# A change to a kernel

A Trainium2 kernel in raw Bass. Each change is traced through the code before it is run; then its result is given, and at the end why.

## The inputs

From the reference program:

~~~python
kernel_name = 'mk_gnn_resnorm_d1_gnn_r64_f66c49'
_drawn_inputs = setup_inputs
def setup_inputs(seed: int=0):
    np.random.seed(seed)
    _w = jnp.asarray
    def _rec_inputs():
        import jax
        import jax.numpy as jnp
        _gk = jax.random.key(seed)
        x = -0.000202 + 1 * jax.random.normal(jax.random.fold_in(_gk, 1), (100000, 128), jnp.float32)
        src = jax.random.randint(jax.random.fold_in(_gk, 2), (25000,), 0, 100000, jnp.int32)
        dst = jax.random.randint(jax.random.fold_in(_gk, 3), (25000,), 0, 100000, jnp.int32)
        _o = jnp.argsort(dst, stable=True)
        src = src[_o]
        dst = dst[_o]
        return (x, src, dst)
    x, src, dst = _rec_inputs()
    def _L0_gnn_setup():
        import jax, jax.numpy as jnp
        import numpy as np
        N_NODES = 50000
        N_EDGES = 12500
        H = 128
        T = 2
        key = jax.random.key(seed)
        ks = jax.random.split(key, 8)
        s = 0.05
        return {'h': jax.random.normal(ks[0], (N_NODES, H), jnp.float32), 'edges': jax.random.randint(ks[1], (N_EDGES, 2), 0, N_NODES, jnp.int64), 'W_msg': jax.random.normal(ks[2], (T, 2 * H, 2 * H), jnp.float32) * s, 'b_msg': jax.random.normal(ks[3], (T, 2 * H), jnp.float32) * s, 'W_ih': jax.random.normal(ks[4], (T, 3 * H, 2 * H), jnp.float32) * s, 'W_hh': jax.random.normal(ks[5], (T, 3 * H, H), jnp.float32) * s, 'b_ih': jax.random.normal(ks[6], (T, 3 * H), jnp.float32) * s, 'b_hh': jax.random.normal(ks[7], (T, 3 * H), jnp.float32) * s}
    _L0_gnn_all = _L0_gnn_setup()
    _L0_gnn_in = {k: v for k, v in _L0_gnn_all.items() if k in ('W_msg', 'b_msg', 'W_ih', 'W_hh', 'b_ih', 'b_hh')}
    del _L0_gnn_all
    return {'x': x, 'src': src, 'dst': dst, 'L0_gnn_W_msg': _L0_gnn_in['W_msg'], 'L0_gnn_b_msg': _L0_gnn_in['b_msg'], 'L0_gnn_W_ih': _L0_gnn_in['W_ih'], 'L0_gnn_W_hh': _L0_gnn_in['W_hh'], 'L0_gnn_b_ih': _L0_gnn_in['b_ih'], 'L0_gnn_b_hh': _L0_gnn_in['b_hh']}
def setup_inputs(seed=0):
    import zlib
    import numpy as np
    out = dict(_drawn_inputs(seed))
    spreads = {}
    factors = {'L0_gnn_b_msg': 6.613, 'L0_gnn_b_ih': 5.745, 'L0_gnn_b_hh': 8.0}
    for name, (base, spread) in spreads.items():
        noise = np.random.default_rng([zlib.crc32(name.encode()), seed]).standard_normal(out[name].shape)
        drawn = base * np.exp(spread * noise) if base else spread * noise
        out[name] = jnp.asarray(drawn.astype(out[name].dtype))
    for name, factor in factors.items():
        out[name] = (out[name] * factor).astype(out[name].dtype)
    return out
~~~

## The kernel

This version passes the check below. Parts that the changes do not touch are left out, as marked.

~~~python
from contextlib import ExitStack
import concourse.bass as bass
from concourse import mybir
P = 128
TILES = 4
SLOTS = P * TILES
RING = 4
SUB = 8
LN_RING = 8
QUAD = 4
UNIT = 3
UNITS_1 = 24
OUT_LAG = 8
EARLY = 2
AHEAD = 5
MORE = 3
FIRST = 1
GROUPS = 3
BR = (GROUPS - 1) * 32 + 6
SKIP = float(1 << 20)
EPS = 1e-5
ROUND = float(3 << 22)
# ... lines 23 to 27 left out
ALU = mybir.AluOpType
ACT = mybir.ActivationFunctionType
def build(nc, x, src, dst, W_msg, b_msg, W_ih, W_hh, b_ih, b_hh, out):
    N, H = x.shape
    E = src.shape[0]
    assert H == P and W_msg.shape[0] == 2
    NB = -(-E // SLOTS)
    NT = NB * TILES
    EP = NB * SLOTS
    LAST = NB - 1
    FULL, REM = divmod(E, P)
    C1 = NT - P
    assert FULL == NT - 1 and 1 < REM < P - 1 and 0 < C1 < P and N < (1 << 17)
    SUBS = -(-N // (P * SUB))
    TAIL_P = (N - (SUBS - 1) * P * SUB) // SUB
    assert SUBS == 2 * NB and (SUBS - 1) * P * SUB + TAIL_P * SUB == N and 0 < TAIL_P < P
    QUADS = SUBS // QUAD
    LISTS = 10
    assert FULL - P > 16 and (FULL - P) % 16 and C1 // 32 * 32 <= (FULL - P) // 16 * 16
    assert SUBS - QUADS * QUAD == 2 and LAST % 2 == 0
    ROOT_STEPS = 12
    GUESS = float(0x5f3759df - (1 << 30) - (1 << 22))
    GROUP_STEP = [q * (NB + MORE) // QUADS - 1 for q in range(QUADS + 1)]
    STAT_STEP = [GROUP_STEP[s // QUAD] + s % QUAD // 2 for s in range(SUBS)]
    APPLY_STEP = [STAT_STEP[s] + (2 if s < QUADS * QUAD else 1) for s in range(SUBS)]
    assert EARLY == sum(g < 0 for g in STAT_STEP) and min(b - a for a, b in zip(GROUP_STEP, GROUP_STEP[1:])) >= 2
    STEPS = APPLY_STEP[-1] + 1
    assert NB < STEPS <= NB + OUT_LAG
    STATS = [[(s, j) for s in range(SUBS) if STAT_STEP[s] == g for j in range(SUB // 2)] for g in range(2 * NB)]
    APPLIES = [[(s, r) for s in range(SUBS) if APPLY_STEP[s] == g for r in range(SUB)] for g in range(2 * NB)]
    UNITS = -(-NT // UNIT)
    BATCH = 4
    BATCH_BLOCKS = BATCH * UNIT // TILES
    assert BATCH_BLOCKS * TILES == BATCH * UNIT
    UNIT_STEP = [10 + u * 37 // UNITS_1 for u in range(UNITS_1)] + [NB + u for u in range(UNITS - UNITS_1)]
    UNIT_OF = {g: u for u, g in enumerate(UNIT_STEP)}
    assert len(UNIT_OF) == UNITS and UNIT_STEP[UNITS_1 - 1] < NB - 1 and UNIT_STEP[-1] < 2 * NB - 6
    ctx = ExitStack()
    with ctx:
        def sb(name, shape, dt=F32):
            return ctx.enter_context(nc.sbuf_tensor(name, shape, dt))
        def ps(name):
            return ctx.enter_context(nc.psum_tensor(name, [P, SLOTS], F32))
        def sem(name):
            return ctx.enter_context(nc.semaphore(name))
        def sems(name, n):
            return [sem(f"{name}{k}") for k in range(n)]
        table = nc.dram_tensor("h_rows", [2 * EP, P], F32, kind="Internal").ap()
        xd_spill = nc.dram_tensor("xd_spill", [NB, P, SLOTS], F32, kind="Internal").ap()
        rows_d = nc.dram_tensor("rows_d", [3, EP], BF16, kind="Internal").ap()
        deg_d = nc.dram_tensor("deg_d", [1, EP], U16, kind="Internal").ap()
        srcf_d = nc.dram_tensor("srcf_d", [1, EP], F32, kind="Internal").ap()
        h1 = sb("h1", [P, EP])
        srcbuf = [sb(f"srcbuf{k}", [P, SLOTS]) for k in range(RING)]
        dstbuf = [sb(f"dstbuf{k}", [P, SLOTS]) for k in range(RING)]
        aT = [sb(f"aT{k}", [P, SLOTS]) for k in range(2)]
        dhT = [sb(f"dhT{k}", [P, SLOTS]) for k in range(2)]
        hT = [sb(f"hT{k}", [P, SLOTS]) for k in range(2)]
        rn = sb("rn", [P, SLOTS])
        zz = sb("zz", [P, SLOTS])
        dd = sb("dd", [P, SLOTS])
        same = [sb(f"same{k}", [P, SLOTS], BF16) for k in range(2)]
        degl = [sb(f"degl{k}", [GROUPS * 32, SLOTS], BF16) for k in range(3)]
        deg_rep = [sb(f"deg_rep{k}", [P, SLOTS], U16) for k in range(2)]
        rows = [sb(f"rows{k}", [P, SLOTS]) for k in range(2)]
        lnbuf = [sb(f"lnbuf{k}", [P, SUB, P]) for k in range(LN_RING)]
        WA = [sb(f"WA{t}", [P, 3 * P]) for t in range(2)]
        WD = [sb(f"WD{t}", [P, 3 * P]) for t in range(2)]
        WH = [sb(f"WH{t}", [P, 3 * P]) for t in range(2)]
        WB = [sb(f"WB{t}", [BR, 3 * P], BF16) for t in range(2)]
        bias = [sb(f"bias{t}", [P, 4]) for t in range(2)]
        idw = sb("idw", [P, 2 * P])
        ident = idw[:, 1:P + 1]
        first_idx = sb("first_idx", [P, 2, FIRST * TILES], I32)
        idx = sb("idx", [P, 3, NT], I32)
        pos = sb("pos", [P, NT], I32)
        srcq = sb("srcq", [P, NT])
        own = sb("own", [P, NT])
        own_less = sb("own_less", [P, NT])
        base = sb("base", [P, NT])
        signs = sb("signs", [P, NT])
        find = [sb(f"find{k}", [P, BATCH * UNIT]) for k in range(4)]
        above = [sb(f"above{c}", [P, UNIT * P], F16) for c in range(2)]
        src_bc = [sb(f"src_bc{k}", [P, UNIT * P]) for k in range(2)]
        hi_tab = [sb(f"hi_tab{c}", [P, P + 1], F16) for c in range(2)]
        lo_tab = [sb(f"lo_tab{c}", [P, P + 1], F16) for c in range(2)]
        edge_col = sb("edge_col", [P, 2])
        st = [sb(f"st{k}", [P, QUAD * SUB // 2, 6]) for k in range(2)]
        small = [sb(f"small{k}", [P, 5, QUAD * SUB]) for k in range(2)]
        f_st = [sb(f"f_st{k}", [P, TILES, 6]) for k in range(2)]
        f_small = [sb(f"f_small{k}", [P, 5, 2 * TILES]) for k in range(2)]
        psS, psD, psR, psZ, psN, psI, psH, psV = (ps(n) for n in ("psS", "psD", "psR", "psZ", "psN", "psI", "psH", "psV"))
        off = [12 * SLOTS]
        def over_h1(cols, dt=F32):
            a = h1[:, off[0]:off[0] + cols]
            off[0] += cols
            return a if dt is F32 else a.bitcast(dt)
        raw_src = over_h1(2 * P, I32)
        raw_dst = over_h1(2 * (P + 2), I32).rearrange("p (c f) -> p c f", c=2)
        f_src, f_dst = (over_h1(2 * P) for _ in range(2))
        near = over_h1(2 * (P + 2)).rearrange("p (c f) -> p c f", c=2)
        f_same = over_h1(2 * P)
        f_out = over_h1(2 * P)
        f_node, f_head, f_local, f_deg = (over_h1(2 * P) for _ in range(4))
# ... lines 132 to 195 left out
        src_turned = sem("src_turned")
        dst_turned = sem("dst_turned")
        scan_a = sem("scan_a")
        scanned = sem("scanned")
        hT_ready = sem("hT_ready")
        r_done = sem("r_done")
        n_done = sem("n_done")
        i_done = sem("i_done")
        z_done = sem("z_done")
        r_ready = sem("r_ready")
        z_ready = sem("z_ready")
        rh_done = sem("rh_done")
        npre_done = sem("npre_done")
        tanh_done = sem("tanh_done")
        diff_done = sem("diff_done")
        zd_done = sem("zd_done")
        updated = sem("updated")
        back_done = sem("back_done")
        rows_ready = sem("rows_ready")
# ... lines 215 to 233 left out
        block = ctx.enter_context(nc.Block())
        def cols(b):
            return slice(b * SLOTS, (b + 1) * SLOTS)
        def tcol(t):
            return slice(t * P, (t + 1) * P)
        def group(i):
            return slice(32 * i, 32 * i + 6)
        def sub_rows(ap, s):
            a = s * P * SUB
            return ap[a:min(N, a + P * SUB), :].rearrange("(p r) f -> p r f", r=SUB)
        def sub_p(s):
            return TAIL_P if s == SUBS - 1 else P
        def unit_tiles(u):
            return range(u * UNIT, min(NT, (u + 1) * UNIT))
        def idx_bank(k):
            return psI[:, 0:2 * P] if k == 2 else psV[:, k * 2 * P:(k + 1) * 2 * P]
        def rank(c):
            return P if c == 0 else C1
        def table_rows(half, b):
            a = half * EP + b * SLOTS
            return table[a:a + SLOTS, :].rearrange("(p t) f -> p (t f)", t=TILES)
        @block.sync
        def _(sp):
            def src_list(t0, t1):
                c = t0 // P
                sp.dma_start(raw_src[t0 - c * P:t1 - c * P, c * P:(c + 1) * P],
                             src[t0 * P:t1 * P].rearrange("(t p) -> t p", p=P)).then_inc(lists_in, 16)
            def dst_windows(t0, t1):
                c = t0 // P
                sp.dma_start(raw_dst[t0 - c * P:t1 - c * P, c, :],
                             bass.AP(dst.tensor, t0 * P - 1, [[P, t1 - t0], [1, P + 2]])).then_inc(lists_in, 16)
            def in_row(to, a):
                sp.dma_start(to, a.rearrange("(a n) -> a n", a=1)).then_inc(lists_in, 16)
# ... lines 267 to 278 left out
            def same_load(g):
                b, k = g % NB, g % 2
                if g >= 2:
                    sp.wait_ge(scan_a, g - 1)
                sp.dma_start(same[k][:, :], rows_d[0:1, cols(b)].broadcast_to([P, SLOTS])).then_inc(same_in[k], 16)
            def degl_load(g):
                b, d = g % NB, g % 3
                if g >= 3:
                    sp.wait_ge(z_done, g - 2)
                for i in range(GROUPS):
                    sp.dma_start(degl[d][32 * i:32 * i + 6, :],
                                 bass.AP(rows_d.tensor, EP + b * SLOTS, [[EP, 2], [0, 3], [1, SLOTS]]))\
                      .then_inc(degl_in[d], 16)
            def deg_load(g):
                b, k = g % NB, g % 2
                if g >= 2:
                    sp.wait_ge(scanned, g - 1)
                sp.dma_start(deg_rep[k][:, :], deg_d[:, cols(b)].broadcast_to([P, SLOTS])).then_inc(deg_in[k], 16)
            def row_load(g):
                same_load(g)
                deg_load(g)
                degl_load(g)
            def src_load(u):
                k, t = u % 2, unit_tiles(u)
                n = len(t) * P
                if u >= 2:
                    sp.wait_ge(above_ready, u - 1)
                sp.dma_start(src_bc[k][:, 0:n], srcf_d[:, t[0] * P:t[0] * P + n].broadcast_to([P, n]))\
                  .then_inc(srcbc_in[k], 16)
            def ln_load(s):
                k = s % LN_RING
                if s >= LN_RING:
                    sp.wait_ge(ln_out[k], s // LN_RING * 16)
                sp.dma_start(lnbuf[k][0:sub_p(s)], sub_rows(x, s)).then_inc(ln_in[k], 16)
            def spill(b):
                k = b % RING
                sp.wait_ge(src_in[k], (b // RING + 1) * 16 * TILES)
                sp.dma_start(table_rows(1, b), srcbuf[k][:, :]).then_inc(src_spilled[k], 16)
                sp.wait_ge(dst_in[k], (b // RING + 1) * 16 * TILES)
                sp.dma_start(xd_spill[b], dstbuf[k][:, :]).then_inc(dst_spilled[k], 16)
            def rows_store(b):
                sp.wait_ge(rows_ready, b + 1)
                sp.dma_start(table_rows(0, b), rows[b % 2][:, :]).then_inc(rows_out[b % 2], 16)
            def stream(g):
                for s in range(SUBS):
                    if STAT_STEP[s] == g + 1:
                        ln_load(s)
            def list_store(done, d, t):
                sp.dma_start(d[0:P * P].rearrange("(t p) -> t p", p=P), t[:, 0:P]).then_inc(done, 16)
                sp.dma_start(d[P * P:EP].rearrange("(t p) -> t p", p=P), t[0:C1, P:2 * P]).then_inc(done, 16)
# ... lines 329 to 362 left out
            def xd_load(b):
                k = b % RING
                if b < RING:
                    sp.wait_ge(dst_spilled[k], (LAST - k) // RING * 16 + 16)
                    sp.wait_ge(dst_turned, NB)
                else:
                    sp.wait_ge(y_done, b - RING + 1)
                sp.dma_start(dstbuf[k][:, :], xd_spill[b]).then_inc(xd_in[k], 16)
# ... lines 371 to 381 left out
        def _(pool):
            nc.gpsimd.memset(idw[:, :], 0.0).then_inc(consts, 1)
            pool.wait_ge(consts, 1)
            nc.gpsimd.affine_select(out=ident, in_=ident, compare_op=ALU.not_equal, fill=1.0,
                                    base=0, pattern=[[-1, P]], channel_multiplier=1).then_inc(consts, 1)
            nc.gpsimd.iota(own_i.rearrange("p (b t) -> p b t", t=TILES), pattern=[[SLOTS, NB], [1, TILES]], base=EP,
                           channel_multiplier=TILES).then_inc(own_set, 1)
            def gather(buf, rows_of, index, done):
                for t in range(TILES):
                    nc.gpsimd.indirect_dma_start(
                        out=buf[:, tcol(t)], out_offset=None, in_=rows_of,
                        in_offset=bass.IndirectOffsetOnAxis(ap=index(t), axis=0)).then_inc(done, 16)
            pool.wait_ge(fast_in, 2 * 16)
            for b in range(NB):
# ... lines 396 to 398 left out
                if b >= RING:
                    pool.wait_ge(src_turned, b - RING + 1)
                    pool.wait_ge(src_spilled[k], b // RING * 16)
                I, o = (first_idx, b * TILES) if b < FIRST else (idx, b * TILES)
                gather(srcbuf[k], x, lambda t: I[:, 0, o + t:o + t + 1], src_in[k])
                if b >= RING:
                    pool.wait_ge(dst_turned, b - RING + 1)
                    pool.wait_ge(dst_spilled[k], b // RING * 16)
                gather(dstbuf[k], x, lambda t: I[:, 1, o + t:o + t + 1], dst_in[k])
            def gather_2(b):
                g = NB + b
                k = g % RING
                pool.wait_ge(pos_ready, b // BATCH_BLOCKS + 1)
                pool.wait_ge(src_turned, g - RING + 1)
                if b < RING:
                    pool.wait_ge(src_spilled[k], g // RING * 16)
                gather(srcbuf[k], table, lambda t: pos[:, b * TILES + t:b * TILES + t + 1], src_in[k])
            def scatter(b):
                pool.wait_ge(f_done, b + 1)
                for t in range(TILES):
                    c = b * TILES + t
                    nc.gpsimd.indirect_dma_start(
                        out=out, out_offset=bass.IndirectOffsetOnAxis(ap=idx[:, 2, c:c + 1], axis=0),
                        in_=h1[:, tcol(c)], in_offset=None, bounds_check=N - 1, oob_is_err=False,
                    ).then_inc(final_out[b % RING], 16)
            for k in range(RING):
# ... lines 425 to 439 left out
        def _(pe):
            pe.wait_ge(consts, 2)
            def turn_ih(t, c, to):
                for o, g in enumerate((2, 0, 1)):
                    last = nc.tensor.transpose(to[:, o * P:(o + 1) * P], wih_sb[t][:, g, c * P:(c + 1) * P], ident)
                last.then_inc(w_turned, 1)
            def turn_hh(t, to):
                for g in range(3):
                    last = nc.tensor.transpose(to[:, g * P:(g + 1) * P], whh_sb[t][:, g, :], ident)
                last.then_inc(w_turned, 1)
            def mult_msg(t, part_of, to):
                for c in range(2):
                    last = nc.tensor.matmul(to[:, 0:3 * P], wmsg_sb[t][:, c, part_of * P:(part_of + 1) * P],
                                            wihT[t][:, c, :], start=(c == 0), stop=(c == 1))
                last.then_inc(w_mult, 1)
            def mult_bias(t, to):
                for c in range(2):
                    last = nc.tensor.matmul(to[0:BR, 0:3 * P], bm_rep[t][:, c, :], wihT[t][:, c, :],
                                            start=(c == 0), stop=(c == 1))
                last.then_inc(w_mult, 1)
            pe.wait_ge(w_in[0], 6 * 16)
            turn_ih(0, 0, psS)
            turn_ih(0, 1, psD)
            turn_hh(0, psR)
            nc.tensor.transpose(psH[:, 0:16], brow[0:16, :], ident[0:16, 0:16]).then_inc(b_turned, 1)
            pe.wait_ge(w_copied, 2)
            mult_msg(0, 0, psZ)
            pe.wait_ge(idx_f, 1)
            for k, f in enumerate((f_src, f_node, f_out)):
                for c in range(2):
                    last = nc.tensor.transpose(idx_bank(k)[:, c * P:(c + 1) * P], f[:, c * P:(c + 1) * P], ident)
            last.then_inc(idx_t, 1)
            mult_msg(0, 1, psN)
            pe.wait_ge(ends_ready, 1)
            for k, f in enumerate((f_local, f_head)):
                for c in range(2):
                    last = nc.tensor.matmul(psS[0:1, (2 * k + c) * P:(2 * k + c + 1) * P],
                                            f[:, c * P + P - 1:c * P + P], ident, start=True, stop=True)
            last.then_inc(ends_row, 1)
            pe.wait_ge(bm_ready, 1)
            pe.wait_ge(w_copied, 3)
            mult_bias(0, psR)
            pe.wait_ge(carry_row, 1)
            for c in range(2):
                last = nc.tensor.matmul(psH[:, c:c + 1], carry[0:1, c * P:(c + 1) * P], ones_f[0:1, 0:1],
                                        start=True, stop=True)
            last.then_inc(carry_in, 1)
            def turn_src(g):
                k = g % RING
                pe.wait_ge(src_in[k], (g // RING + 1) * 16 * TILES)
                if g >= 1:
                    pe.wait_ge(scan_a, g)
                for t in range(TILES):
                    last = nc.tensor.transpose(psS[:, tcol(t)], srcbuf[k][:, tcol(t)], ident)
                last.then_inc(src_turned, 1)
            def turn_dst(b):
                k = b % RING
                pe.wait_ge(dst_in[k], (b // RING + 1) * 16 * TILES)
                if b >= 1:
                    pe.wait_ge(hT_ready, b)
                for t in range(TILES):
                    last = nc.tensor.transpose(psD[:, tcol(t)], dstbuf[k][:, tcol(t)], ident)
                last.then_inc(dst_turned, 1)
            def gates(g):
                t, b = divmod(g, NB)
                v, d = g % 2, g % 3
                n_, r_, z_ = (slice(k * P, (k + 1) * P) for k in range(3))
                h = hT[v][:, :] if t == 0 else h1[:, cols(b)]
                if g >= 1:
                    pe.wait_ge(r_ready, g)
                if t == 0:
                    pe.wait_ge(hT_ready, b + 1)
                else:
                    pe.wait_ge(updated, b + 1)
                nc.tensor.matmul(psR[:, :], WH[t][:, 0:P], h, start=True, stop=False)
                pe.wait_ge(scan_a, g + 1)
                nc.tensor.matmul(psR[:, :], WA[t][:, r_], aT[v][:, :], start=False, stop=False)
                pe.wait_ge(scanned, g + 1)
                nc.tensor.matmul(psR[:, :], WD[t][:, r_], dhT[v][:, :], start=False, stop=False)
                pe.wait_ge(degl_in[d], (g // 3 + 1) * 16 * GROUPS)
                if b == 0:
                    pe.wait_ge(w_ready, t + 1)
                nc.tensor.matmul(psR[:, :], WB[t][group(0), r_], degl[d][group(0), :], start=False, stop=True).then_inc(r_done, 1)
                if g >= 1:
                    pe.wait_ge(npre_done, g)
                nc.tensor.matmul(psI[:, :], WB[t][group(1), n_], degl[d][group(1), :], start=True, stop=False)
                if g >= 1:
                    pe.wait_ge(z_ready, g)
                nc.tensor.matmul(psZ[:, :], WB[t][group(2), z_], degl[d][group(2), :], start=True, stop=False)
                if g >= 1:
                    pe.wait_ge(rh_done, g)
                nc.tensor.matmul(psN[:, :], WH[t][:, 2 * P:3 * P], h, start=True, stop=True).then_inc(n_done, 1)
                nc.tensor.matmul(psI[:, :], WA[t][:, n_], aT[v][:, :], start=False, stop=False)
                nc.tensor.matmul(psI[:, :], WD[t][:, n_], dhT[v][:, :], start=False, stop=True).then_inc(i_done, 1)
                if t == 1 and b >= 1:
                    back(g - 1)
                nc.tensor.matmul(psZ[:, :], WH[t][:, P:2 * P], h, start=False, stop=False)
                nc.tensor.matmul(psZ[:, :], WA[t][:, z_], aT[v][:, :], start=False, stop=False)
                nc.tensor.matmul(psZ[:, :], WD[t][:, z_], dhT[v][:, :], start=False, stop=True).then_inc(z_done, 1)
            def back(g):
                t, b = divmod(g, NB)
                pe.wait_ge(updated, g + 1)
                if t == 0:
                    if b >= 1:
                        pe.wait_ge(rows_ready, b)
                else:
                    pe.wait_ge(rows_ready, NB)
                    if b >= 1:
                        pe.wait_ge(y_done, b)
                for k in range(TILES):
                    a = h1[:, tcol(b * TILES + k)] if t == 0 else hT[g % 2][:, tcol(k)]
                    last = nc.tensor.transpose(psH[:, tcol(k)], a, ident)
                last.then_inc(back_done, 1)
            def find_rows(u):
                pe.wait_ge(above_ready, u + 1)
                if u >= 1:
                    pe.wait_ge(signs_done, u)
                    pe.wait_ge(base_done, u)
                else:
                    pe.wait_ge(tables_ready, 1)
                for i in range(len(unit_tiles(u))):
                    n = 0
                    for c in range(2):
                        for tab in (hi_tab, lo_tab):
                            last = nc.tensor.matmul(psV[:, i * (P + 1):(i + 1) * (P + 1)],
                                                    above[c][0:rank(c), tcol(i)], tab[c][0:rank(c), :],
                                                    start=(n == 0), stop=(n == 3))
                            n += 1
                last.then_inc(found, 1)
            def spare(b):
                if b == 0:
                    pe.wait_ge(w_in[1], 3 * 16)
                    turn_ih(1, 0, psV)
                elif b == 1:
                    pe.wait_ge(w_copied, 4)
                    turn_ih(1, 1, psV)
# ... lines 576 to 587 left out
                elif b == 6:
                    pe.wait_ge(w_taken, 6)
                    pe.wait_ge(own_set, 2)
                    for c in range(2):
                        last = nc.tensor.matmul(psV[0:rank(c), c:c + 1], own[0:1, c * P:c * P + rank(c)],
                                                ones_f[0:1, 0:1], start=True, stop=True)
                    last.then_inc(base_turned, 1)
                elif b in (7, 8):
                    pe.wait_ge(planes_ready, b - 6)
                    W = 2 * P + 1
                    if b == 7:
                        nc.tensor.matmul(psV[:, 0:W], idw[:, 0:P], planes[:, 0, :], start=True, stop=False)
                        last = nc.tensor.matmul(psV[:, 0:W], neg_id[0:C1, :], planes[0:C1, 1, :], start=False,
                                                stop=True)
                    else:
                        nc.tensor.matmul(psV[0:C1, 0:W], idw[0:C1, 0:C1], planes[0:C1, 1, :], start=True, stop=False)
                        last = nc.tensor.matmul(psV[0:C1, 0:W], idw[:, P:P + C1], planes[:, 0, :], start=False,
                                                stop=True)
                    last.then_inc(shifted, 1)
            turn_src(0)
# ... lines 608 to 620 left out
                if g == NB:
                    turn_src(g + 1)
                if g < 9:
                    spare(g)
                if g in UNIT_OF:
                    find_rows(UNIT_OF[g])
                if 1 <= g < NB:
                    back(g - 1)
                if g == LAST:
                    back(g)
                    turn_src(NB)
            back(2 * NB - 1)
        @block.scalar
        def _(act):
            with nc.allow_non_contiguous_dma(reason="the first indices, one per partition"):
                for k, a in enumerate((src, dst)):
                    nc.scalar.dma_start(first_idx[:, k, :],
                                        a[0:FIRST * SLOTS].rearrange("(t p) -> p t", p=P)).then_inc(fast_in, 16)
            def weights(t):
                nc.scalar.dma_start(wih_sb[t], W_ih[t].rearrange("(g m) f -> m g f", g=3)).then_inc(w_in[t], 16)
                nc.scalar.dma_start(whh_sb[t], W_hh[t].rearrange("(g m) f -> m g f", g=3)).then_inc(w_in[t], 16)
                nc.scalar.dma_start(wmsg_sb[t], W_msg[t].rearrange("(c m) f -> m c f", c=2)).then_inc(w_in[t], 16)
            weights(0)
            nc.scalar.dma_start(brow[0:4, :], b_msg.rearrange("t (c m) -> (t c) m", m=P)).then_inc(w_in[0], 16)
            nc.scalar.dma_start(brow[4:10, :], b_ih.rearrange("t (g m) -> (t g) m", m=P)).then_inc(w_in[0], 16)
            nc.scalar.dma_start(brow[10:16, :], b_hh.rearrange("t (g m) -> (t g) m", m=P)).then_inc(w_in[0], 16)
            def copy_ih(t, c, from_, n):
                act.wait_ge(w_turned, n)
                nc.scalar.activation(wihT[t][:, c, :], from_[:, 0:3 * P], ACT.Copy).then_inc(w_copied, 1)
            def copy_hh(t, from_, n):
                act.wait_ge(w_turned, n)
                nc.scalar.activation(WH[t][:, :], from_[:, 0:3 * P], ACT.Copy).then_inc(w_copied, 1)
            copy_ih(0, 0, psS, 1)
            copy_ih(0, 1, psD, 2)
            copy_hh(0, psR, 3)
            weights(1)
            def evac_h(b):
                act.wait_ge(dst_turned, b + 1)
                if b >= 2:
                    act.wait_ge(z_done, b - 1)
                    act.wait_ge(diff_done, b - 1)
                nc.scalar.activation(hT[b % 2][:, :], psD[:, :], ACT.Copy).then_inc(hT_ready, 1)
            def sigmoid_r(g):
                act.wait_ge(r_done, g + 1)
                if g >= 1:
                    act.wait_ge(updated, g)
                nc.scalar.activation(rn[:, :], psR[:, :], ACT.Sigmoid, bias=bias[g // NB][:, 0:1])\
                  .then_inc(r_ready, 1)
            def sigmoid_z(g):
                act.wait_ge(z_done, g + 1)
                if g >= 1:
                    act.wait_ge(zd_done, g)
                nc.scalar.activation(zz[:, :], psZ[:, :], ACT.Sigmoid, bias=bias[g // NB][:, 1:2])\
                  .then_inc(z_ready, 1)
            def tanh(g):
                act.wait_ge(npre_done, g + 1)
                nc.scalar.activation(rn[:, :], rn[:, :], ACT.Tanh, bias=bias[g // NB][:, 2:3]).then_inc(tanh_done, 1)
            def evac_rows(b):
                act.wait_ge(back_done, b + 1)
                if b >= 2:
                    act.wait_ge(rows_out[b % 2], b // 2 * 16)
                nc.scalar.activation(rows[b % 2][:, :], psH[:, :], ACT.Copy).then_inc(rows_ready, 1)
            def ln_apply(g, i0, i1):
                for s, r in APPLIES[g][i0:i1]:
                    q, n, v = s // QUAD, sub_p(s), s // QUAD % 2
                    if r == 0:
                        act.wait_ge(ln_coef, q + 1 if q < QUADS else q + 1 + s % QUAD)
                    c = s % QUAD * SUB + r
                    last = nc.scalar.activation(lnbuf[s % LN_RING][0:n, r, :], lnbuf[s % LN_RING][0:n, r, :],
                                                ACT.Identity, bias=small[v][0:n, 4, c:c + 1],
                                                scale=small[v][0:n, 3, c:c + 1])
                    if r == SUB - 1:
                        last.then_inc(ln_done, 1)
            def ln_store(g, first):
                pieces = [s for s in range(SUBS) if APPLY_STEP[s] == g]
                for s in pieces[0:1] if first else pieces[1:]:
                    k = s % LN_RING
                    act.wait_ge(ln_done, s + 1)
                    nc.scalar.dma_start(sub_rows(out, s), lnbuf[k][0:sub_p(s)]).then_inc(ln_out[k], 16)
            def mark_above(u):
                n = len(unit_tiles(u)) * P
                act.wait_ge(srcbc_in[u % 2], (u // 2 + 1) * 16)
                if u >= 1:
                    act.wait_ge(found, u)
                else:
                    act.wait_ge(tables_ready, 1)
                for c in range(2):
                    last = nc.scalar.activation(above[c][0:rank(c), 0:n], src_bc[u % 2][0:rank(c), 0:n], ACT.Sign,
                                                bias=edge_col[0:rank(c), c:c + 1])
                last.then_inc(above_ready, 1)
            def sum_signs(u):
                act.wait_ge(found, u + 1)
                for i, t in enumerate(unit_tiles(u)):
                    V = psV[:, i * (P + 1):i * (P + 1) + P]
                    last = nc.scalar.activation(V, V, ACT.Sign,
                                                bias=srcq[:, t:t + 1], scale=-1.0, accum_out=signs[:, t:t + 1])
                last.then_inc(signs_done, 1)
            def search(g):
                if g - 1 in UNIT_OF:
                    sum_signs(UNIT_OF[g - 1])
                if g in UNIT_OF:
                    mark_above(UNIT_OF[g])
            def spare(b):
                if b in (1, 2):
                    copy_ih(1, b - 1, psV, b + 3)
                elif b == 3:
                    copy_hh(1, psV, 6)
            evac_h(0)
            for b in range(NB):
# ... lines 730 to 737 left out
                tanh(b)
                ln_store(b, True)
                ln_apply(b, 10, 14)
                sigmoid_z(b)
                if b == 0:
                    evac_h(1)
                else:
                    evac_rows(b - 1)
                ln_apply(b, 14, None)
            evac_rows(LAST)
            def f_apply(b):
                act.wait_ge(f_coef, b // 2 + 1)
                S = f_small[b // 2 % 2]
                for t in range(TILES):
                    c, o = tcol(b * TILES + t), b % 2 * TILES + t
                    last = nc.scalar.activation(h1[:, c], h1[:, c], ACT.Identity, bias=S[:, 4, o:o + 1],
                                                scale=S[:, 3, o:o + 1])
                last.then_inc(f_done, 1)
            for b in range(NB):
# ... lines 757 to 764 left out
                tanh(g)
                ln_store(g, True)
                ln_apply(g, 10, None)
                sigmoid_z(g)
# ... lines 769 to 771 left out
        def _(dve):
            links = [0]
            def link(ins):
                links[0] += 1
                ins.then_inc(prep_v, 1)
                dve.wait_ge(prep_v, links[0])
# ... lines 778 to 790 left out
            def rows_of(T):
                return T.rearrange("p a (b c) -> p (a b) c", b=2)
            def piece_stats(pieces):
                for s, j in pieces:
                    k, n, v = s % LN_RING, sub_p(s), s // QUAD % 2
                    if j == 0:
                        dve.wait_ge(ln_in[k], (s // LN_RING + 1) * 16)
                    last = nc.vector.bn_stats(st[v][0:n, s % QUAD * (SUB // 2) + j, :],
                                              lnbuf[k][0:n, 2 * j:2 * j + 2, :].rearrange("p r f -> p f r"))
                    if j == SUB // 2 - 1:
                        last.then_inc(ln_bn, 1)
# ... lines 802 to 834 left out
            def take(to, from_, n):
                dve.wait_ge(w_mult, n)
                return nc.vector.tensor_copy(to, from_).then_inc(w_taken, 1)
            take(WA[0][:, :], psZ[:, 0:3 * P], 1)
            dve.wait_ge(ends_row, 1)
            link(nc.vector.tensor_copy(ends[0:1, :], psS[0:1, :]))
            nc.vector.tensor_tensor_scan(carry[0:1, 1:2 * P + 1], ends[0:1, 2 * P:4 * P], ends[0:1, 0:2 * P], 0.0,
                                         ALU.mult, ALU.add).then_inc(carry_row, 1)
            take(WD[0][:, :], psN[:, 0:3 * P], 2)
            dve.wait_ge(carry_in, 1)
            link(nc.vector.tensor_copy(carry_col, psH[:, 0:2]))
# ... lines 846 to 853 left out
            dve.wait_ge(consts, 2)
            for i in range(GROUPS):
                one = ident[group(i), 32 * i:32 * i + 6]
                last = nc.vector.tensor_tensor(sel[group(i), 0:3], one[:, 0:3], one[:, 3:6], ALU.add)
            link(last)
            def gate_bias(t):
                i, h = 4 + 3 * t, 10 + 3 * t
                nc.vector.tensor_tensor(bias[t][:, 0:2], bcol[:, i:i + 2], bcol[:, h:h + 2], ALU.add)
                nc.vector.tensor_copy(bias[t][:, 2:3], bcol[:, i + 2:i + 3])
                return nc.vector.tensor_copy(bias[t][:, 3:4], bcol[:, h + 2:h + 3])
            def bias_rows(t, n):
                if t == 1:
                    take(bias_f[0:BR, :], psV[0:BR, 0:3 * P], n)
                dve.wait_ge(w_taken, n)
                rem = bias_f
                for k in range(3):
                    link(nc.vector.tensor_copy(part[k][0:BR, :], rem[0:BR, :]))
                    if k < 2:
                        link(nc.vector.tensor_tensor(rest[k][0:BR, :], rem[0:BR, :], part[k][0:BR, :], ALU.subtract))
                        rem = rest[k]
                link(nc.vector.tensor_scalar(pick[0][0:BR, :], part[0][0:BR, :], sel[0:BR, 0:1], None, ALU.mult))
                link(nc.vector.scalar_tensor_tensor(out=pick[1][0:BR, :], in0=part[1][0:BR, :], scalar=sel[0:BR, 1:2],
                                                    in1=pick[0][0:BR, :], op0=ALU.mult, op1=ALU.add))
                return nc.vector.scalar_tensor_tensor(out=WB[t][:, :], in0=part[2][0:BR, :], scalar=sel[0:BR, 2:3],
                                                      in1=pick[1][0:BR, :], op0=ALU.mult, op1=ALU.add)
            take(bias_f[0:BR, :], psR[0:BR, 0:3 * P], 3)
            for t in range(2):
                gate_bias(t)
            def scan_src(g):
                v, b = g % 2, g % NB
                dve.wait_ge(same_in[v], (g // 2 + 1) * 16)
                dve.wait_ge(src_turned, g + 1)
                if g >= 2:
                    dve.wait_ge(z_done, g - 1)
                if b >= 1:
                    dve.wait_ge(scan_a, g)
                nc.vector.tensor_tensor_scan(aT[v][:, :], same[v][:, :], psS[:, :],
                                             aT[1 - v][:, SLOTS - 1:SLOTS] if b >= 1 else 0.0,
                                             ALU.mult, ALU.add).then_inc(scan_a, 1)
            def times_deg(g):
                t, b = divmod(g, NB)
                v = g % 2
                dve.wait_ge(deg_in[v], (g // 2 + 1) * 16)
                if t == 0:
                    dve.wait_ge(hT_ready, b + 1)
                else:
                    dve.wait_ge(updated, b + 1)
                nc.vector.tensor_tensor(dhT[v][:, :], deg_rep[v][:, :], hT[v][:, :] if t == 0 else h1[:, cols(b)],
                                        ALU.mult).then_inc(scanned, 1)
            def reset_h(g):
                dve.wait_ge(r_ready, g + 1)
                dve.wait_ge(n_done, g + 1)
                nc.vector.scalar_tensor_tensor(out=rn[:, :], in0=psN[:, :], scalar=bias[g // NB][:, 3:4],
                                               in1=rn[:, :], op0=ALU.add, op1=ALU.mult).then_inc(rh_done, 1)
            def add_input(g):
                dve.wait_ge(i_done, g + 1)
                dve.wait_ge(rh_done, g + 1)
                nc.vector.tensor_tensor(rn[:, :], rn[:, :], psI[:, :], ALU.add).then_inc(npre_done, 1)
            def h_minus_n(g):
                t, b = divmod(g, NB)
                dve.wait_ge(tanh_done, g + 1)
                if t == 0:
                    dve.wait_ge(hT_ready, b + 1)
                nc.vector.tensor_tensor(dd[:, :], hT[g % 2][:, :] if t == 0 else h1[:, cols(b)], rn[:, :],
                                        ALU.subtract).then_inc(diff_done, 1)
            def update(g):
                t, b = divmod(g, NB)
                dve.wait_ge(z_ready, g + 1)
                dve.wait_ge(diff_done, g + 1)
                nc.vector.tensor_tensor(dd[:, :], zz[:, :], dd[:, :], ALU.mult).then_inc(zd_done, 1)
                dve.wait_ge(zd_done, g + 1)
                if t == 1:
                    dve.wait_ge(back_done, g - 1)
                nc.vector.tensor_tensor(h1[:, cols(b)] if t == 0 else hT[g % 2][:, :], rn[:, :], dd[:, :],
                                        ALU.add).then_inc(updated, 1)
            def root_step(S, T, c, scale, eps):
                if c == 0:
                    return nc.vector.tensor_scalar(S[:, 1, :], T[:, :, 2], scale * -0.5, eps * -0.5,
                                                   ALU.mult, ALU.add)
                if c == 1:
                    return nc.vector.tensor_scalar(S[:, 0, :].bitcast(I32), S[:, 1, :].bitcast(I32), -0.5, GUESS,
                                                   ALU.mult, ALU.add)
                if c % 3 == 2:
                    return nc.vector.tensor_tensor(S[:, 2, :], S[:, 0, :], S[:, 0, :], ALU.mult)
                if c % 3 == 0:
                    return nc.vector.tensor_tensor(S[:, 2, :], S[:, 2, :], S[:, 1, :], ALU.mult)
                return nc.vector.scalar_tensor_tensor(out=S[:, 0, :], in0=S[:, 2, :], scalar=1.5, in1=S[:, 0, :],
                                                      op0=ALU.add, op1=ALU.mult)
            def root_end(S, T, times):
                nc.vector.tensor_scalar(S[:, 3, :], S[:, 0, :], times, None, ALU.mult)
                return nc.vector.scalar_tensor_tensor(out=S[:, 4, :], in0=T[:, :, 1], scalar=-times, in1=S[:, 0, :],
                                                      op0=ALU.mult, op1=ALU.mult)
            def ln_stats(g, i0, i1):
                piece_stats(STATS[g][i0:i1])
            def ln_roots(g):
                for q in range(QUADS):
                    if STAT_STEP[q * QUAD + QUAD - 1] == g:
                        ln_root(q, q * QUAD, q * QUAD + QUAD)
                if STAT_STEP[SUBS - 1] == g:
                    for s in range(QUADS * QUAD, SUBS):
                        ln_root(QUADS, s, s + 1)
            chains = [0]
            def ln_root(q, s0, s1):
                v = q % 2
                n = sub_p(s1 - 1)
                c0, c1 = (s0 - q * QUAD) * SUB, (s1 - q * QUAD) * SUB
                S, T = small[v][0:n, :, c0:c1], rows_of(st[v][0:n, :, :])[:, c0:c1, :]
                dve.wait_ge(ln_bn, s1)
                if q >= 2:
                    dve.wait_ge(ln_done, (q - 1) * QUAD)
                for c in range(ROOT_STEPS - 1):
                    if c:
                        dve.wait_ge(ln_chain, chains[0])
                    root_step(S, T, c, 4.0 / P, EPS).then_inc(ln_chain, 1)
                    chains[0] += 1
                dve.wait_ge(ln_chain, chains[0])
                root_end(S, T, 2.0).then_inc(ln_coef, 1)
            def take_base(u):
                t = unit_tiles(u)
                n = len(t)
                dve.wait_ge(signs_done, u + 1)
                nc.vector.tensor_copy(base[:, t[0]:t[0] + n].rearrange("p (a b) -> p a b", b=1),
                                      psV[:, 0:n * (P + 1)].rearrange("p (a b) -> p a b", b=P + 1)[:, :, P:P + 1])\
                  .then_inc(base_done, 1)
            finds = [0]
            def place(i):
                t0, t1 = i * BATCH * UNIT, min(NT, (i + 1) * BATCH * UNIT)
                n, u1 = t1 - t0, min(UNITS, (i + 1) * BATCH)
                T, F, M, D = (f[:, 0:n] for f in find)
                s, o = signs[:, t0:t1], slice(t0, t1)
                def next_(ins):
                    finds[0] += 1
                    ins.then_inc(find_v, 1)
                    dve.wait_ge(find_v, finds[0])
# ... lines 988 to 996 left out
            def search(g):
                if g - 1 in UNIT_OF:
                    u = UNIT_OF[g - 1]
                    take_base(u)
                    if u % BATCH == BATCH - 1 or u == UNITS - 1:
                        place(u // BATCH)
            def spare(b):
# ... lines 1004 to 1037 left out
                elif b in (8, 9):
                    c = b - 8
                    n = rank(c)
                    D = steps[0:n, c, :]
# ... lines 1042 to 1076 left out
            def final_row(b):
                dve.wait_ge(xd_in[b % RING], (b // RING + 1) * 16)
                dve.wait_ge(back_done, NB + b + 1)
                dve.wait_ge(z_done, NB + b + 1)
                nc.vector.tensor_tensor(h1[:, cols(b)], psH[:, :], dstbuf[b % RING][:, :], ALU.add).then_inc(y_done, 1)
            def y_stats(b):
                v = b // 2 % 2
                dve.wait_ge(y_done, b + 1)
                for j in range(2):
                    a = h1[:, b * SLOTS + 2 * j * P:b * SLOTS + 2 * (j + 1) * P].rearrange("p (r f) -> p f r", r=2)
                    nc.vector.bn_stats(f_st[v][:, b % 2 * 2 + j, :], a).then_inc(f_bn, 1)
            def y_root(m, cs, blocks=2):
                v, n = m % 2, blocks * TILES
                S, T = f_small[v][:, :, 0:n], rows_of(f_st[v][:, :, :])[:, 0:n, :]
                for c in cs:
                    if c == 0:
                        dve.wait_ge(f_bn, 4 * m + 2 * blocks)
                        if m >= 2:
                            dve.wait_ge(f_done, 2 * m - 2)
                    else:
                        dve.wait_ge(f_chain, m * (ROOT_STEPS - 1) + c)
                    if c < ROOT_STEPS - 1:
                        root_step(S, T, c, 1.0 / P, EPS).then_inc(f_chain, 1)
                    else:
                        root_end(S, T, 1.0).then_inc(f_coef, 1)
            scan_src(NB)
# ... lines 1103 to 1131 left out
_INS = ["x", "src", "dst", "L0_gnn_W_msg", "L0_gnn_b_msg", "L0_gnn_W_ih", "L0_gnn_W_hh", "L0_gnn_b_ih", "L0_gnn_b_hh"]
def kernel(**inputs):
# ... lines 1134 to 1139 left out
    for name in _INS:
        a = np.ascontiguousarray(inputs[name])
        arrays[f"in_{name}"] = a
        args.append(nc.dram_tensor(f"in_{name}", a.shape, mb.dt.from_np(a.dtype), kind="ExternalInput").ap())
    out = nc.dram_tensor("out_rows", arrays["in_x"].shape, mb.dt.float32, kind="ExternalOutput").ap()
# ... lines 1145 to 1148 left out
~~~

## The check

Each version is built for the chip and then run in the instruction-level simulator with its race detector on. The run must end, and the outputs must be finite and agree with the reference within bounds. A version can fail by a data race, a semaphore race, a deadlock, NaN or inf, wrong values, a read of memory that it has not written, or a refusal by the build. The simulator fills memory that was never written with NaN and refuses most reads of bytes that still belong to an earlier tile.

## Change 1, to the kernel above

~~~diff
--- before.py
+++ after.py
@@ -84,7 +84,6 @@
         dhT = [sb(f"dhT{k}", [P, SLOTS]) for k in range(2)]
         hT = [sb(f"hT{k}", [P, SLOTS]) for k in range(2)]
         rn = sb("rn", [P, SLOTS])
-        zz = sb("zz", [P, SLOTS])
         dd = sb("dd", [P, SLOTS])
         same = [sb(f"same{k}", [P, SLOTS], BF16) for k in range(2)]
         degl = [sb(f"degl{k}", [GROUPS * 32, SLOTS], BF16) for k in range(3)]
@@ -497,6 +496,7 @@
                 pe.wait_ge(dst_in[k], (b // RING + 1) * 16 * TILES)
                 if b >= 1:
                     pe.wait_ge(hT_ready, b)
+                    pe.wait_ge(scanned, b)
                 for t in range(TILES):
                     last = nc.tensor.transpose(psD[:, tcol(t)], dstbuf[k][:, tcol(t)], ident)
                 last.then_inc(dst_turned, 1)
@@ -516,19 +516,19 @@
                 nc.tensor.matmul(psR[:, :], WA[t][:, r_], aT[v][:, :], start=False, stop=False)
                 pe.wait_ge(scanned, g + 1)
                 nc.tensor.matmul(psR[:, :], WD[t][:, r_], dhT[v][:, :], start=False, stop=False)
+                if g >= 1:
+                    pe.wait_ge(rh_done, g)
+                nc.tensor.matmul(psN[:, :], WH[t][:, 2 * P:3 * P], h, start=True, stop=True).then_inc(n_done, 1)
                 pe.wait_ge(degl_in[d], (g // 3 + 1) * 16 * GROUPS)
                 if b == 0:
                     pe.wait_ge(w_ready, t + 1)
                 nc.tensor.matmul(psR[:, :], WB[t][group(0), r_], degl[d][group(0), :], start=False, stop=True).then_inc(r_done, 1)
                 if g >= 1:
-                    pe.wait_ge(npre_done, g)
+                    pe.wait_ge(updated, g)
                 nc.tensor.matmul(psI[:, :], WB[t][group(1), n_], degl[d][group(1), :], start=True, stop=False)
                 if g >= 1:
-                    pe.wait_ge(z_ready, g)
+                    pe.wait_ge(zd_done, g)
                 nc.tensor.matmul(psZ[:, :], WB[t][group(2), z_], degl[d][group(2), :], start=True, stop=False)
-                if g >= 1:
-                    pe.wait_ge(rh_done, g)
-                nc.tensor.matmul(psN[:, :], WH[t][:, 2 * P:3 * P], h, start=True, stop=True).then_inc(n_done, 1)
                 nc.tensor.matmul(psI[:, :], WA[t][:, n_], aT[v][:, :], start=False, stop=False)
                 nc.tensor.matmul(psI[:, :], WD[t][:, n_], dhT[v][:, :], start=False, stop=True).then_inc(i_done, 1)
                 if t == 1 and b >= 1:
@@ -663,18 +663,16 @@
             def sigmoid_r(g):
                 act.wait_ge(r_done, g + 1)
                 if g >= 1:
-                    act.wait_ge(updated, g)
+                    act.wait_ge(tanh_done, g)
                 nc.scalar.activation(rn[:, :], psR[:, :], ACT.Sigmoid, bias=bias[g // NB][:, 0:1])\
                   .then_inc(r_ready, 1)
             def sigmoid_z(g):
                 act.wait_ge(z_done, g + 1)
-                if g >= 1:
-                    act.wait_ge(zd_done, g)
-                nc.scalar.activation(zz[:, :], psZ[:, :], ACT.Sigmoid, bias=bias[g // NB][:, 1:2])\
+                nc.scalar.activation(psZ[:, :], psZ[:, :], ACT.Sigmoid, bias=bias[g // NB][:, 1:2])\
                   .then_inc(z_ready, 1)
             def tanh(g):
                 act.wait_ge(npre_done, g + 1)
-                nc.scalar.activation(rn[:, :], rn[:, :], ACT.Tanh, bias=bias[g // NB][:, 2:3]).then_inc(tanh_done, 1)
+                nc.scalar.activation(psI[:, :], rn[:, :], ACT.Tanh, bias=bias[g // NB][:, 2:3]).then_inc(tanh_done, 1)
             def evac_rows(b):
                 act.wait_ge(back_done, b + 1)
                 if b >= 2:
@@ -898,7 +896,9 @@
                     dve.wait_ge(hT_ready, b + 1)
                 else:
                     dve.wait_ge(updated, b + 1)
-                nc.vector.tensor_tensor(dhT[v][:, :], deg_rep[v][:, :], hT[v][:, :] if t == 0 else h1[:, cols(b)],
+                if g >= 2:
+                    dve.wait_ge(z_done, g - 1)
+                nc.vector.tensor_tensor(dhT[v][:, :], deg_rep[v][:, :], psD[:, :] if t == 0 else h1[:, cols(b)],
                                         ALU.mult).then_inc(scanned, 1)
             def reset_h(g):
                 dve.wait_ge(r_ready, g + 1)
@@ -914,17 +914,17 @@
                 dve.wait_ge(tanh_done, g + 1)
                 if t == 0:
                     dve.wait_ge(hT_ready, b + 1)
-                nc.vector.tensor_tensor(dd[:, :], hT[g % 2][:, :] if t == 0 else h1[:, cols(b)], rn[:, :],
+                nc.vector.tensor_tensor(dd[:, :], hT[g % 2][:, :] if t == 0 else h1[:, cols(b)], psI[:, :],
                                         ALU.subtract).then_inc(diff_done, 1)
             def update(g):
                 t, b = divmod(g, NB)
                 dve.wait_ge(z_ready, g + 1)
                 dve.wait_ge(diff_done, g + 1)
-                nc.vector.tensor_tensor(dd[:, :], zz[:, :], dd[:, :], ALU.mult).then_inc(zd_done, 1)
+                nc.vector.tensor_tensor(dd[:, :], psZ[:, :], dd[:, :], ALU.mult).then_inc(zd_done, 1)
                 dve.wait_ge(zd_done, g + 1)
                 if t == 1:
                     dve.wait_ge(back_done, g - 1)
-                nc.vector.tensor_tensor(h1[:, cols(b)] if t == 0 else hT[g % 2][:, :], rn[:, :], dd[:, :],
+                nc.vector.tensor_tensor(h1[:, cols(b)] if t == 0 else hT[g % 2][:, :], psI[:, :], dd[:, :],
                                         ALU.add).then_inc(updated, 1)
             def root_step(S, T, c, scale, eps):
                 if c == 0:
~~~

### Trace

1. The diff, hunk by hunk.
- Allocation: `zz` ([P, 512] F32) goes.
- `turn_dst`: adds `pe.wait_ge(scanned, b)` before psD is overwritten.
- `gates`: the psN matmul and its `rh_done` wait move ahead of the `degl_in`/`w_ready` waits. The psI wait changes from `npre_done, g` to `updated, g`, and the psZ wait from `z_ready, g` to `zd_done, g`.
- `sigmoid_r`: waits `tanh_done, g` instead of `updated, g`. `sigmoid_z`: in place in psZ, with its wait dropped. `tanh`: reads rn, writes psI.
- `times_deg`: reads psD for t == 0 and adds `z_done, g - 1` for g >= 2.
- `h_minus_n` and `update`: read psI for rn and psZ for zz.

2. Sizes and legality. NB = ceil(25000/512) = 49, so g runs 0..97. Each `ps` tensor is 512 fp32, 2 KiB, one bank, and eight names take eight banks. ScalarE now writes fp32 to psZ and psI, which the Trainium skill's PSUM page allows for 4-byte dtypes. That page also limits a VectorE instruction to one PSUM tensor input. The new forms are deg_rep with psD, hT or h1 with psI, psZ with dd, and psI with dd: one PSUM operand each. SBUF use falls.

3. psD. Could ScalarE and VectorE read it together, or PE overwrite it early? For b=0, `evac_h(0)` increments `hT_ready` to 1, and `times_deg(0)` waits `hT_ready, b + 1` = 1, so the two reads do not overlap. `turn_dst(1)` waits `hT_ready` 1 and `scanned` 1, the second reached only by `times_deg(0)`. At b=20 the values are 20 and 20. The last, `turn_dst(48)`, waits 48 and 48. `evac_h(b+1)` needs `dst_turned` b+2, which follows that scan. The new wait closes the bank. The values equal hT's, an fp32 Copy of psD.

4. dhT. Does dropping the hT read loosen the write of `dhT[v]`? The earlier readers are the WD matmuls of gates(g-2), the last being psZ's, which increments `z_done` to g-1. The added `dve.wait_ge(z_done, g - 1)` names that count: g=2 waits 1, g=97 waits 96. `scan_src` uses the same condition for aT. Closed.

5. hT. `evac_h(b)` still waits `z_done, b - 1` and `diff_done, b - 1`, which cover the matmuls and `h_minus_n(b-2)`. In round two, update(49) writes hT[1], last read by gates(47); it waits `z_ready` 50, far later. update(51) waits `back_done` 50, so back(49) has read hT[1]. Closed.

6. psI through one g. PE writes three matmuls and increments `i_done`; `add_input(g)` reads and increments `npre_done`; `tanh(g)` waits `npre_done, g + 1` and writes psI; `h_minus_n` waits `tanh_done, g + 1`; `update` waits `diff_done`, then reads psI and increments `updated`. PE's next first matmul waits `updated, g`, which is update(g-1). At g=1 that is 1, at g=49 it is 49, at g=97 it is 97. The old `npre_done` would have been too early; the replacement is exact. The first matmul has start=True, so tanh data left there are overwritten.

7. psZ. `sigmoid_z(g)` waits `z_done, g + 1`, after the stop matmul. `update(g)` waits `z_ready, g + 1`, reads psZ and increments `zd_done`. PE's next psZ matmul waits `zd_done, g`. The dropped ScalarE wait protected zz from the old reader; `z_done` g+1 now comes only after PE passed `zd_done, g`. Closed.

8. rn. Readers are now `reset_h`, `add_input` and `tanh`. `sigmoid_r(g)` overwrites it after `tanh_done` = g, and tanh(g-1) itself waited for `npre_done` g, hence for `add_input(g-1)`. `reset_h(g)` waits `r_ready, g + 1`. No late reader of rn remains in the printed lines.

9. psN moved. For g >= 1, `rh_done, g` says reset_h(g-1) has read the bank. For g=0 psN held mult_msg(0, 1), read by `take(WD[0][:, :], psN...)`, and the matmul now precedes `w_ready`. What orders them? It follows the psR matmul that reads WD[0], the output of that same take, after `scanned` 1; that matmul already needs take 2 complete. The first gates(0) matmul also overwrites psR, the source of take 3, so the ordering must exist before gates(0). The explicit wait would sit in lines 608 to 620, left out. VectorE is strict FIFO by the skill's tensor-engine page, and several `link` waits separate take 2 from `times_deg(0)`. Nothing printed shows the moved matmul losing this order.
WH[t] columns 2P:3P come from the same single activation as columns 0:P used at the top of gates. For t=1 they share its conditions too.

10. Interleaving psN inside the open psR group: different banks, so start=True on psN clears only psN's bits. `reset_h` waits both `r_ready` and `n_done`, so their reversed order does not matter.

11. Can the later waits make a cycle? gates(g) waits update(g-1) before i_done(g). update(g-1) needs z_ready g, hence z_done of gates(g-1), already issued. For t=1 it needs `back_done` g-2, i.e. back(g-3), issued inside gates(g-2) or, at the join, after gates(48) or earlier. Nothing there comes later on PE. ScalarE reaches sigmoid_z(g-1) after tanh(g-1), before any printed evac_rows(g-2). In the old code r_ready g+1 already required `updated` g, so VectorE could not place reset_h(g) before update(g-1).

12. Could `turn_dst(b+1)`, waiting scanned b+1, block its own supplier? times_deg(b) needs hT_ready b+1, deg_in and z_done b-1, i.e. gates(b-2). gates(b) itself signals nothing before waiting scanned b+1, so placing the transpose before gates(b) asks for nothing new from gates. The exact PE and VectorE step order is in left-out lines (608-620, 1042-1076); one possible cycle would be scan_src(b+1) ahead of times_deg(b) together with turn_dst(b+1) ahead of turn_src(b+1), which nothing printed shows.

13. Weighing. Matching changed waits: psD by `scanned`, psI by `updated`, psZ by `zd_done`, dhT by `z_done`, rn by `tanh_done`; hT, which loses a reader, keeps its waits. The riskiest new access is the VectorE read of psD against the next transpose, closed by `pe.wait_ge(scanned, b)`. The remaining doubt lies in unprinted issue order. The forecast is a pass.

Verdict before the run: it passes the check (chance of passing: 87 in 100).

### Result

The version passed the check. It also gave the right result on a Trainium2 chip.

## Why change 1 passed

A near version failed with a data race:

~~~text
PsumBankConflict: PSUM bank conflict (core 0): DVE READ(psD) and the earlier Activation READ(psD) both use PSUM bank 1, partitions 0-31, and nothing orders them: the earlier instruction is Activation instruction #15 and engine DVE is only synchronized with Activation instructions through #11.
Prior Instruction I-8873 : ACT Activation wait:S[dst_turned]>=1 out=[dt.float32@hT0_set:[[512, 128], [1, 512]]] in=[dt.float32@psD_set:[[512, 128], [1, 512]], 0, 1, 0] func=ActivationFunctionType.Copy  update:S[hT_ready]++1
[cut]
~~~

From that version to this one:

~~~diff
--- before.py
+++ after.py
@@ -663,4 +663,6 @@
             def sigmoid_r(g):
                 act.wait_ge(r_done, g + 1)
+                if g >= 1:
+                    act.wait_ge(tanh_done, g)
                 nc.scalar.activation(rn[:, :], psR[:, :], ACT.Sigmoid, bias=bias[g // NB][:, 0:1])\
                   .then_inc(r_ready, 1)
@@ -892,5 +894,5 @@
                 dve.wait_ge(deg_in[v], (g // 2 + 1) * 16)
                 if t == 0:
-                    dve.wait_ge(dst_turned, b + 1)
+                    dve.wait_ge(hT_ready, b + 1)
                 else:
                     dve.wait_ge(updated, b + 1)
~~~

`times_deg` now reads psD for t == 0, while `evac_h(b)` has ScalarE copy the same psD into hT. Both read what `turn_dst(b)` wrote, and the transpose alone does not order one behind the other. The deciding rule is on the PSUM skill page, and the message agrees: two engines may not access one bank × quadrant at once, read against read included.

`dve.wait_ge(hT_ready, b + 1)` keeps it right: `evac_h(b)` increments `hT_ready` on completion. Change 1 leaves that line alone. In the kernel above it guarded a read of hT itself; with that read moved to psD, it now keeps the two psD readers apart.

The near version waited `dst_turned, b + 1` there, which orders VectorE only behind the transpose. Its message names `DVE READ(psD)` against `Activation READ(psD)` on bank 1. The prior instruction waits `S[dst_turned]>=1`, writes `hT0_set` and increments `hT_ready`, so it is `evac_h(0)`; the VectorE side is likely `times_deg(0)`. VectorE was synchronized with Activation only through #11, and the copy is #15.

The added `pe.wait_ge(scanned, b)` covers the later hazard, the next transpose into psD. A version without that line: not run. The two versions also differ in the `tanh_done` wait of `sigmoid_r`; the message does not concern it, and no run isolates it.

The trace in hindsight. Step 3 decided it: `times_deg(0)` waits `hT_ready` 1, "so the two reads do not overlap". That is the fault the near version shows. Step 13 credits another line, `pe.wait_ge(scanned, b)`, which closes the transpose hazard, not this one.

Step 5's "last read by gates(47)" is incomplete: `h_minus_n(47)` also reads hT[1]. It is covered, since `update(47)` already waits `diff_done` 48.

Step 9's order of take 2 before the moved psN matmul is inferred partly from left-out lines; strict FIFO issue alone does not prove completion. Steps 11 and 12 also rest on unprinted step order. The pass settles those doubts for the simulator, and the correct chip run is separate evidence of a right result there.

To carry over. When an operand is moved from an SBUF copy to its PSUM source, check that the reader still waits for the copying engine's completion, not merely for the TensorE write, since two engines' reads of one bank × quadrant also collide.
